# A change to a kernel

A Trainium2 kernel in raw Bass. Each change is traced through the code before it is run; then its result is given, and at the end why.

## The inputs

The reference program's inputs, by name, type and shape:

~~~text
x: float32 [16, 128, 1024]
ctx_4096: float32 [16, 128, 1024]
g_xattn: float32 [1]
g_ffn: float32 [1]
L0_xattn_Wq: float32 [1024, 1024]
L0_xattn_Wk: float32 [1024, 256]
L0_xattn_Wv: float32 [1024, 256]
L0_xattn_Wo: float32 [1024, 1024]
L0_ffn_W_gate: float32 [2752, 1024]
L0_ffn_W_up: float32 [2752, 1024]
L0_ffn_W_down: float32 [1024, 2752]
~~~

## The kernel

This version passes the check below. Parts that the changes do not touch are left out, as marked.

~~~python
from contextlib import ExitStack
import concourse.bass as bass
from concourse import mybir
P = 128
BATCH, SEQ, D = 16, 128, 1024
HEADS, KV_HEADS, HD = 32, 8, 32
GQ = HEADS // KV_HEADS
F = 2752
EPS = 1e-5
SCALE = float(HD) ** -0.5
TOK = 512
NB = TOK // SEQ
NG = BATCH // NB
K8 = D // P
HALF = 512
NH = D // HALF
NQ = D // P
NKV = 2 * KV_HEADS * HD // P
FT = F // P
FR = F - FT * P
NC = NQ + NKV + 2 * FT + 1
WKV, WFF, WMIX = NQ, NQ + NKV, NC - 1
CS = 4
NO = D // P
NR = NO + FT + 1
RS = 4
UNITS = NB * NH * GQ
PAIRS = UNITS // 2
BLOCKS = 4
# ... lines 30 to 36 stand in the diff
ALU = mybir.AluOpType
AX_X = mybir.AxisListType.X
def gated_cross_attention_ffn(nc, x, ctx_t, wc, wr, g_xattn, g_ffn, out):
    with ExitStack() as ctx:
        end = [(nc.sbuf_base + 31) // 32 * 32]
        def at(name, shape, dt, offset):
            return nc.alloc_sbuf_tensor_at(name, shape, dt, offset=offset)
        def sb(name, shape, dt=F32):
            size = 4
            for n in shape[1:]:
                size *= n
            offset = end[0]
# ... lines 49 to 55 stand in the diff
        wr_h, _ = sb("wr_h", [P, RS, D], F32R)
        wr_l, _ = sb("wr_l", [P, RS, D], F32R)
        wr_raw, _ = sb("wr_raw", [P, D])
        kc_h, _ = sb("kc_h", [P, 2, TOK], F32R)
        kc_l, _ = sb("kc_l", [P, 2, TOK], F32R)
        vc_h, _ = sb("vc_h", [P, NB, 2 * P], F32R)
        vc_l, _ = sb("vc_l", [P, NB, 2 * P], F32R)
        qo_h, o_qh = sb("qo_h", [P, 2 * GQ, TOK], F32R)
        qo_l, o_ql = sb("qo_l", [P, 2 * GQ, TOK], F32R)
        h_h = at("h_h", [P, 4, TOK], F32R, o_qh)
        h_l = at("h_l", [P, 4, TOK], F32R, o_ql)
        x1, o_x1 = sb("x1", [P, NB, D])
        pt_h = at("pt_h", [P, 2, 4, 2 * P], F32R, o_x1)
        pt_l = at("pt_l", [P, 2, 4, 2 * P], F32R, o_x1 + 8192)
        xn, o_kb = sb("xn", [P, NB, D])
        kb_h = at("kb_h", [P, NB, HALF], F32R, o_kb)
        kb_l = at("kb_l", [P, NB, HALF], F32R, o_kb + 8192)
        ct_h = at("ct_h", [P, 2, K8, P], F32R, o_kb)
        ct_l = at("ct_l", [P, 2, K8, P], F32R, o_kb + 8192)
        ct_raw, o_vp = sb("ct_raw", [P, 2, K8 * P])
        vp_h = at("vp_h", [P, 2, 4, P], F32R, o_vp)
        vp_l = at("vp_l", [P, 2, 4, P], F32R, o_vp + 4096)
        pb, o_pb = sb("pb", [P, 4, HALF])
# ... lines 79 to 84 stand in the diff
        psum_, _ = sb("psum_", [P, 4, 4])
        rinv, _ = sb("rinv", [P, 4, 4])
        st, _ = sb("st", [P, 2, 12])
        mv, _ = sb("mv", [P, NB, 2])
        ve, _ = sb("ve", [P, NB])
        rstd, _ = sb("rstd", [P, NB])
        mhalf, _ = sb("mhalf", [P, 1])
        gates, _ = sb("gates", [P, 2])
        tg, _ = sb("tg", [P, 2])
        ps = ctx.enter_context(nc.psum_tensor("ps", [P, 8, HALF], F32))
        def sem(name):
            return ctx.enter_context(nc.semaphore(name))
        ident_zero = sem("ident_zero")
        consts = sem("consts")
# ... lines 99 to 104 stand in the diff
        stored = sem("stored")
        wc_hi, wc_lo = sem("wc_hi"), sem("wc_lo")
        wr_hi, wr_lo = sem("wr_hi"), sem("wr_lo")
        ct_hi, ct_lo = sem("ct_hi"), sem("ct_lo")
        q_hi, q_lo = sem("q_hi"), sem("q_lo")
        pt_hi, pt_lo = sem("pt_hi"), sem("pt_lo")
        o_hi, o_lo = sem("o_hi"), sem("o_lo")
        v_hi, v_lo = sem("v_hi"), sem("v_lo")
        k_hi, k_lo = sem("k_hi"), sem("k_lo")
        xt1_hi, xt1_lo = sem("xt1_hi"), sem("xt1_lo")
        xt2_hi, xt2_lo = sem("xt2_hi"), sem("xt2_lo")
        h_hi, h_lo = sem("h_hi"), sem("h_lo")
        wc_used = sem("wc_used")
        o_first = sem("o_first")
        o_done = sem("o_done")
        s_done = sem("s_done")
        pt_done = sem("pt_done")
        pv_done = sem("pv_done")
        kv_done = sem("kv_done")
        kt_done = sem("kt_done")
        xt1_done, xt2_done = sem("xt1_done"), sem("xt2_done")
# ... lines 126 to 132 left out
        exped = sem("exped")
# ... lines 134 to 140 left out
        rs1, rs2 = sem("rs1"), sem("rs2")
        xn1_ready, xn2_ready = sem("xn1_ready"), sem("xn2_ready")
# ... lines 143 to 145 left out
        def wcn(g, i, last):
            return g * NC + (NKV + i - (NKV if last and i >= WFF else 0))
        def used(g, i):
# ... lines 149 to 155 stand in the diff
        block = ctx.enter_context(nc.Block())
# ... lines 157 to 168 stand in the diff
                    sp.wait_ge(ct_lo, G * NB + (b - 1))
                sp.dma_start(ct_raw[:, b % 2, :], src).then_inc(ct_in[b % 2], 16)
            def body(g, last):
                for i in (4, 5):
                    load_wc(g, i, last)
                pos = [6, 7, 8, 9, 10, 11] if not last else [6, 7, 12, 13, 14, 15]
                for n, i in enumerate(pos):
                    load_wc(g, i, last)
                    if n < 4:
                        load_wr(g, n)
                load_wr(g, 4)
# ... lines 180 to 193 stand in the diff
                load_wr(g, 8)
                if not last:
                    for i in (14, 15):
                        load_wc(g, i, last)
                    sp.wait_ge(kv_done, g * NB + 2 * NB)
                    src = x[bass.ds(g * NB + NB, NB), :, :]
                    sp.dma_start(xn[:, :, :], src.rearrange("t p n -> p t n")).then_inc(xn_in, 16)
                with sp.Fori(0, LOOPS) as i:
                    for c in range(4):
                        for n in (16 + 2 * c, 17 + 2 * c):
                            sp.wait_ge(wc_lo, wcn(g, n, last) - 1 + i * 8)
                            sp.dma_start(wc_raw[:, n % 2, :],
                                         wc[bass.ds(i * 8 + n, 1), :, :].rearrange("o p n -> (o p) n")
                                         ).then_inc(wc_in[n % 2], 16)
                        n = 9 + c
                        sp.wait_ge(wr_lo, g * NR + n + i * 4)
                        sp.dma_start(wr_raw[:, :],
                                     wr[bass.ds(i * 4 + n, 1), :, :].rearrange("o p n -> (o p) n")
                                     ).then_inc(wr_in, 16)
                for f in range(4 * LOOPS, FT + 1):
                    for n in (16 + 2 * f, 17 + 2 * f):
                        if n < NC:
                            load_wc(g, n, last)
                        elif n > NC and not last:
                            load_wc(g + 1, n - NC - 1, False)
                    if 9 + f < NR:
                        load_wr(g, 9 + f)
                for t in range(NB):
                    sp.wait_ge(y_free, g * (CHUNKS * YN) + (4 + (CHUNKS - 1) * YN + 2 * t + 2))
# ... lines 223 to 244 stand in the diff
                body(g, False)
            body(NG - 1, True)
            sp.wait_ge(stored, 16 * NB * NG + 1)
        @block.gpsimd
        def _(pool):
# ... lines 250 to 255 left out
            def rsqrt(G, t, mv_ready, per, done, n):
                pool.wait_ge(mv_ready, G * NB + (t + 1))
                pool.sem_inc(passed, 1)
                nc.gpsimd.tensor_scalar(ve[:, t:t + 1], mv[:, t, 1:2], EPS, None, ALU.add).then_inc(ve_ready, 1)
                pool.wait_ge(ve_ready, per)
# ... lines 261 to 267 stand in the diff
                                           else buf[:, :, :, :].bitcast(F32), 0.0)
                ins.then_inc(kb_zero, 1)
                for n in range(UNITS):
                    pool.wait_ge(inverted, g * UNITS + (n + 1))
# ... lines 272 to 274 left out
                for t in range(NB):
                    rsqrt(g, t, mv2, g * (2 * NB) + (NB + t + 1), rs2, None)
# ... lines 277 to 279 left out
            for t in range(NB):
                rsqrt(0, t, mv1, t + 1, rs1, None)
# ... lines 282 to 285 left out
        def _(act):
            def copy(out, in_, scale=1.0):
                return nc.scalar.activation(out, in_, ACT.Copy, scale=scale)
            def split_wc(g, i, last, extra=0, arrived=None):
# ... lines 290 to 297 stand in the diff
                    act.wait_ge(kv_done, G * NB + (b - 1))
                copy(ct_h[:, b % 2, :, :], ct_raw[:, b % 2, :].rearrange("p (k m) -> p k m", k=K8)).then_inc(ct_hi, 1)
            def kv_out(G, b):
                act.wait_ge(kv_done, G * NB + (b + 1))
                if b >= 2:
                    act.wait_ge(kt_done, G * NB + (b - 1))
                copy(kn[:, b % 2, :], ps[:, b % 2, 0:2 * P]).then_inc(k_nat, 1)
                copy(vc_h[:, b, :], ps[:, b % 2, 2 * P:4 * P]).then_inc(v_hi, 1)
            def kt_out(G, b):
                act.wait_ge(kt_done, G * NB + (b + 1))
                copy(kc_h[:, :, b * P:(b + 1) * P],
                     ps[:, 2 + b % 2, 0:2 * P].rearrange("p (a m) -> p a m", a=2)).then_inc(k_hi, 1)
            def xt_out(G, t, h, done, hi, bank):
                act.wait_ge(done, G * 8 + (2 * t + h + 1))
                copy(xt_h[:, 4 * h:4 * h + 4, t * P:(t + 1) * P],
                     ps[:, bank, :].rearrange("p (k m) -> p k m", k=4)).then_inc(hi, 1)
            def q_out(g, i):
                act.wait_ge(wc_used, used(g, i))
                copy(qo_h[:, i, :], ps[:, 6 + i % 2, :], SCALE).then_inc(q_hi, 1)
            def pt_out(g, n):
                m, gi = n // 2, n % 2
                act.wait_ge(pt_done, g * UNITS + (n + 1))
                if m >= 2:
                    act.wait_ge(pv_done, g * PAIRS + (m - 1))
                copy(pt_h[:, m % 2, :, gi * P:(gi + 1) * P],
                     ps[:, 3 + n % 2, :].rearrange("p (j q) -> p j q", j=4)).then_inc(pt_hi, 1)
            def exps(g, n):
# ... lines 325 to 327 left out
                for j in range(4):
                    ins = nc.scalar.activation(pb[:, n % 4, j * P:(j + 1) * P], ps[:, n % 3, j * P:(j + 1) * P],
# ... lines 330 to 332 left out
            def o_out(g, m):
                k, b = m // NB, m % NB
                act.wait_ge(pv_done, g * PAIRS + (m + 1))
                copy(qo_h[:, 2 * k:2 * k + 2, b * P:(b + 1) * P],
                     ps[:, 5, 0:2 * P].rearrange("p (g q) -> p g q", g=2)).then_inc(o_hi, 1)
            def hidden(g, f, fi, iw, last, splits, tail=False):
# ... lines 339 to 341 left out
                if tail:
                    act.wait_ge(up_free, g * (FT + 1) + (FT + 2))
                else:
                    act.wait_ge(up_free, g * (FT + 1) + (f + 1) + fi * 4)
                if tail:
                    nc.scalar.activation(sg[0:FR, s, :], ps[0:FR, 2, :], ACT.Silu)
                    copy(sg[0:FR, 0, :], ps[FR:P, 2, :]).then_inc(gate_free, 1)
# ... lines 349 to 351 left out
                act.wait_ge(up_free, g * (FT + 1) + (f + 3) + fi * 4)
                copy(h_h[0:rows, f % 4, :], hf[0:rows, s, :]).then_inc(h_hi, 1)
            def body(g, last):
                def split_next(i):
                    j = i + 4 if (not last or i < 4) else i + 8
                    split_wc(g, j, last)
                for i in (0, 1):
                    q_out(g, i)
# ... lines 360 to 369 stand in the diff
                    if n % 8 == 4 and k < 3:
                        q_out(g, 2 * k + 2)
                        split_next(2 * k + 2)
# ... lines 373 to 375 left out
                    if n in (2, 6, 10, 14):
                        split_wr(g, n // 4)
# ... lines 378 to 455 stand in the diff
        @block.vector
        def _(dve):
            def minus(out, whole, hi):
                return nc.vector.tensor_tensor(out, whole, hi.bitcast(F32), ALU.subtract)
            def split_wc(g, i, last, extra=0):
                dve.wait_ge(wc_hi, wcn(g, i, last) + 1 + extra)
                minus(wc_l[:, i % CS, :, :], wc_raw[:, i % 2, :].rearrange("p (k m) -> p k m", k=K8),
# ... lines 463 to 469 stand in the diff
                      ct_h[:, b % 2, :, :]).then_inc(ct_lo, 1)
            def v_out(G, b):
                dve.wait_ge(v_hi, G * NB + (b + 1))
                minus(vc_l[:, b, :], ps[:, b % 2, 2 * P:4 * P], vc_h[:, b, :]).then_inc(v_lo, 1)
            def k_out(G, b):
                dve.wait_ge(k_hi, G * NB + (b + 1))
                minus(kc_l[:, :, b * P:(b + 1) * P], ps[:, 2 + b % 2, 0:2 * P].rearrange("p (a m) -> p a m", a=2),
                      kc_h[:, :, b * P:(b + 1) * P]).then_inc(k_lo, 1)
            def xt_out(G, t, h, hi, lo, bank):
                dve.wait_ge(hi, G * 8 + (2 * t + h + 1))
                where = (slice(None), slice(4 * h, 4 * h + 4), slice(t * P, (t + 1) * P))
                minus(xt_l[where], ps[:, bank, :].rearrange("p (k m) -> p k m", k=4), xt_h[where]).then_inc(lo, 1)
            def q_out(g, i):
                dve.wait_ge(q_hi, g * NQ + (i + 1))
                nc.vector.scalar_tensor_tensor(qo_l[:, i, :], ps[:, 6 + i % 2, :], SCALE, qo_h[:, i, :].bitcast(F32),
                                               ALU.mult, ALU.subtract).then_inc(q_lo, 1)
            def build_kb(g, a, b):
                for kb, kc in ((kb_h, kc_h), (kb_l, kc_l)):
                    for j in range(4):
                        rows = slice(j * HD, (j + 1) * HD)
                        ins = nc.vector.tensor_copy(kb[rows, b, j * P:(j + 1) * P],
                                                    kc[rows, a, b * P:(b + 1) * P].bitcast(F32))
                ins.then_inc(kb_built, 1)
            def build_vp(g, m):
                a, b = m // NB // 2, m % NB
                for vp, vc in ((vp_h, vc_h), (vp_l, vc_l)):
                    dst = bass.AP(vp, (m % 2) * 4 * P, [[8 * P, P], [P + HD, 4], [1, HD]])
                    ins = nc.vector.tensor_copy(dst, vc[:, b, a * P:(a + 1) * P].rearrange("p (j d) -> p j d", j=4).bitcast(F32))
# ... lines 498 to 505 left out
            def pt_out(g, n):
                m, gi = n // 2, n % 2
                dve.wait_ge(pt_hi, g * UNITS + (n + 1))
                where = (slice(None), m % 2, slice(None), slice(gi * P, (gi + 1) * P))
                minus(pt_l[where], ps[:, 3 + n % 2, :].rearrange("p (j q) -> p j q", j=4), pt_h[where]).then_inc(pt_lo, 1)
            def o_out(g, m):
                k, b = m // NB, m % NB
                dve.wait_ge(o_hi, g * PAIRS + (m + 1))
                where = (slice(None), slice(2 * k, 2 * k + 2), slice(b * P, (b + 1) * P))
                minus(qo_l[where], ps[:, 5, 0:2 * P].rearrange("p (g q) -> p g q", g=2), qo_h[where]).then_inc(o_lo, 1)
# ... lines 516 to 522 left out
            def normalise(G, t, dst, src, rs, done):
                dve.wait_ge(rs, G * NB + (t + 1))
                nc.vector.tensor_scalar(dst, src, mv[:, t, 0:1], rstd[:, t:t + 1],
                                        ALU.subtract, ALU.mult).then_inc(done, 1)
# ... lines 527 to 545 left out
            def body(g, last):
# ... lines 547 to 557 left out
                    q_out(g, i)
                    split_next(i)
# ... lines 560 to 572 stand in the diff
                        build_kb(g, 1, b)
                    if n < UNITS:
# ... lines 575 to 581 left out
                        split_next(2 * k + 3)
                    if n in (2, 6, 10, 14):
# ... lines 584 to 591 stand in the diff
                    dve.wait_ge(o_done, g * NB + (t + 1))
                    for d in range(NH):
                        place = x1[:, t, d * HALF:(d + 1) * HALF]
                        nc.vector.scalar_tensor_tensor(place, ps[:, 2 * t + d, :], tg[:, 0:1], place,
                                                       ALU.mult, ALU.add).then_inc(x1_add, 1)
                    dve.wait_ge(x1_add, g * YN + (2 * t + 2))
# ... lines 598 to 627 stand in the diff
                for f in range(4 * LOOPS, FT + 1):
                    t = f - 4 * LOOPS
                    if t < NB and not last:
                        if t == 0:
# ... lines 632 to 644 stand in the diff
                    if t == 3:
                        add_y(g, 8, 0)
                        add_y(g, 9, 0)
                if not last:
# ... lines 649 to 689 stand in the diff
        @block.tensor
        def _(pe):
# ... lines 692 to 695 left out
            def column_tile(out, i, ks):
                s = i % CS
                for k in ks:
                    ins = three(out, wc_h[:, s, k, :], wc_l[:, s, k, :], xt_h[:, k, :], xt_l[:, k, :],
                                k == 0, k == K8 - 1)
                return ins
            def q_tile(g, i, ks):
                if ks[0] == 0:
                    pe.wait_ge(wc_lo, wcn(g, i, False) + 1)
                    if i >= 2:
                        pe.wait_ge(q_lo, g * NQ + (i - 1))
                ins = column_tile(ps[:, 6 + i % 2, :], i, ks)
                if ks[-1] == K8 - 1:
                    ins.then_inc(wc_used, 1)
# ... lines 710 to 719 left out
            def transpose_p(g, n):
                pe.wait_ge(normed, g * UNITS + (n + 1))
                if n >= 2:
                    pe.wait_ge(pt_lo, g * UNITS + (n - 1))
                for j in range(4):
                    ins = pe.transpose(ps[:, 3 + n % 2, j * P:(j + 1) * P], pb[:, n % 4, j * P:(j + 1) * P], ident[:, :])
                ins.then_inc(pt_done, 1)
            def weigh_values(g, m):
                pe.wait_ge(pt_lo, g * UNITS + (2 * m + 2))
                pe.wait_ge(vp_built, g * PAIRS + (m + 1))
                if m >= 1:
                    pe.wait_ge(o_lo, g * PAIRS + m)
                for j in range(4):
                    ins = three(ps[:, 5, 0:2 * P], vp_h[:, m % 2, j, :], vp_l[:, m % 2, j, :],
                                pt_h[:, m % 2, j, :], pt_l[:, m % 2, j, :], j == 0, j == 3)
                ins.then_inc(pv_done, 1)
            def o_part(e, t, d):
                toks, cols = slice(t * P, (t + 1) * P), slice(d * HALF, (d + 1) * HALF)
                return three(ps[:, 2 * t + d, :], qo_h[:, e, toks], qo_l[:, e, toks],
                             wr_h[:, e % RS, cols], wr_l[:, e % RS, cols], e == 0, e == NO - 1)
# ... lines 740 to 755 left out
            def xt(src, h, bank, done):
                for c in range(4):
                    k = 4 * h + c
                    ins = pe.transpose(ps[:, bank, c * P:(c + 1) * P], src[:, k * P:(k + 1) * P], ident[:, :])
# ... lines 760 to 767 left out
            def down(g, c, fi):
                rows = [P, FR if c == CHUNKS - 1 else P]
                pe.wait_ge(wr_lo, g * NR + (NO + 2 * c + 2) + fi * 4)
                pe.wait_ge(h_lo, g * (FT + 1) + (2 * c + 2) + fi * 4)
                for idx in range(YN):
# ... lines 773 to 775 left out
                    for u in range(2):
                        s, r = (2 * c + u) % 4, rows[u]
                        ins = three(ps[:, 4 + idx % 4, :], h_h[0:r, s, toks], h_l[0:r, s, toks],
                                    wr_h[0:r, s, cols], wr_l[0:r, s, cols], u == 0, u == 1)
                    ins.then_inc(y_done, 1)
            def body(g, last):
                pe.wait_ge(xt1_lo, g * 8 + 8)
                pe.wait_ge(y_free, g * (CHUNKS * YN) + 4)
                for i in (0, 1):
                    q_tile(g, i, range(K8))
                for n in range(STEPS):
                    k, r = n // 8, n % 8
                    if k < 3 and r < 7:
                        lo, hi = r * 16 // 7, (r + 1) * 16 // 7
                        for i in range(2):
# ... lines 791 to 808 stand in the diff
                        if t == 0:
                            pe.wait_ge(wr_lo, g * NR + (e + 1))
                        for d in range(NH):
                            ins = o_part(e, t, d)
                    ins.then_inc(o_done, 1)
                G = g + 1
                def xt2(t):
                    pe.wait_ge(xn2_ready, g * NB + (t + 1))
                    for h in range(2):
                        if t < 2:
                            pe.wait_ge(x1_add, g * YN + (6 + 2 * t))
                        else:
                            pe.wait_ge(xt2_lo, g * 8 + (2 * (t - 2) + h + 1))
                        xt(xn2[:, t % 2, :], h, 4 + 2 * (t % 2) + h, xt2_done)
                if not last:
                    pe.wait_ge(wc_lo, wcn(g, WKV + 3, False) + 1)
                    pe.wait_ge(x1_add, g * YN + 2)
                    kv(G, 0)
                    kv(G, 1)
# ... lines 828 to 841 stand in the diff
                    for t in range(NB):
                        xt2(t)
                pe.wait_ge(xt2_lo, g * 8 + 8)
# ... lines 845 to 855 left out
                pe.wait_ge(wc_lo, wcn(g, WMIX, last) + 1)
                pe.wait_ge(gate_free, g * (FT + 1) + (FT + 1))
                column_tile(ps[:, 2, :], WMIX, range(K8)).then_inc(wc_used, 1)
                if not last:
                    for t in range(NB):
                        pe.wait_ge(xn1_ready, g * NB + (NB + t + 1))
                        for h in range(2):
                            q = 2 * t + h
                            if q == 0:
                                pe.wait_ge(up_free, g * (FT + 1) + (FT + 1))
                            elif q == 1:
                                pe.wait_ge(gate_free, g * (FT + 1) + (FT + 2))
                            elif q == 2:
                                pe.wait_ge(up_free, g * (FT + 1) + (FT + 2))
                            elif q == 3:
                                pe.wait_ge(gate_free, g * (FT + 1) + (FT + 3))
                            else:
                                pe.wait_ge(xt1_lo, g * 8 + (8 + q - 3))
                            xt(xn[:, t, :], h, (3, 0, 1, 2)[q % 4], xt1_done)
                down(g, CHUNKS - 1, 0)
            def xt1_first(t):
                pe.wait_ge(xn1_ready, t + 1)
                for h in range(2):
                    if t >= 2:
                        pe.wait_ge(xt1_lo, 2 * (t - 2) + h + 1)
                    xt(x1[:, t, :], h, 4 + 2 * (t % 2) + h, xt1_done)
            pe.wait_ge(consts, 1)
            pe.wait_ge(wc_lo, NKV)
            kv(0, 0)
# ... lines 885 to 898 stand in the diff
def kernel(x, ctx_4096, g_xattn, g_ffn, L0_xattn_Wq, L0_xattn_Wk, L0_xattn_Wv, L0_xattn_Wo,
           L0_ffn_W_gate, L0_ffn_W_up, L0_ffn_W_down):
# ... lines 901 to 903 left out
    def columns(w):
        n = w.shape[1] // P
        return w.reshape(K8, P, n, P).transpose(2, 1, 0, 3).reshape(n, P, K8 * P)
# ... lines 907 to 913 left out
    wc = np.concatenate([columns(heads(wq)), columns(np.concatenate([wk, wv], axis=1)), ffn, mix], axis=0)
    wo_rows = heads(wo.T).T.reshape(NO, P, D)
    wd_rows = np.concatenate([wd, np.zeros((P - FR, D), wd.dtype)], axis=0).reshape(FT + 1, P, D)
    wr = np.concatenate([wo_rows, wd_rows], axis=0)
    ctx_t = np.asarray(ctx_4096).reshape(BATCH, SEQ, K8, P).transpose(0, 3, 2, 1).reshape(BATCH, P, K8 * SEQ)
# ... lines 919 to 930 left out
~~~

## The check

Each version is built for the chip and then run in the instruction-level simulator with its race detector on. The run must end, and the outputs must be finite and agree with the reference within bounds. A version can fail by a data race, a semaphore race, a deadlock, NaN or inf, wrong values, a read of memory that it has not written, or a refusal by the build. The simulator fills memory that was never written with NaN and refuses most reads of bytes that still belong to an earlier tile. The race detector takes semaphore waits and drains, with what follows from them, as order. Queue order serves between TensorE's matmuls and transposes, except in the row-tile case below; on another engine it does not order a compute instruction's write after an earlier compute instruction's read, whatever the distance. It also counts as data races, when nothing orders them, two engines on one PSUM bank and 32-partition quadrant, reads included; two matmuls from different row tiles of one tiling mode into one bank and quadrant; and two Pool instructions in which different Q7 cores both read or both write the same 16 partitions, the cores being counted from each operand's start partition. A wait on an engine's compute instruction covers its earlier compute instructions. Most reads of SBUF or PSUM bytes last written under another tensor's name are refused, padding included.

## Change 1, to the kernel above

~~~diff
--- before.py
+++ after.py
@@ -30,7 +30,7 @@
 CHUNKS = (FT + 1) // 2
 YN = NB * NH
 LOOPS = 4
-STEPS = UNITS + 3
+STEPS = UNITS + 5
 F32 = mybir.dt.float32
 F32R = mybir.dt.float32r
 ACT = mybir.ActivationFunctionType
@@ -49,7 +49,8 @@
             end[0] += (size + 31) // 32 * 32
             return at(name, shape, dt, offset), offset
         xt_h, _ = sb("xt_h", [P, K8, TOK], F32R)
-        xt_l, _ = sb("xt_l", [P, K8, TOK], F32R)
+        xt_l, o_xl = sb("xt_l", [P, K8, TOK], F32R)
+        kv_raw = at("kv_raw", [P, NKV, K8 * P], F32, o_xl)
         wc_h, _ = sb("wc_h", [P, CS, K8, P], F32R)
         wc_l, _ = sb("wc_l", [P, CS, K8, P], F32R)
         wc_raw, _ = sb("wc_raw", [P, 2, K8 * P])
@@ -79,6 +80,7 @@
         xn2 = at("xn2", [P, 2, D], F32, o_pb)
         sg = at("sg", [P, 2, HALF], F32, o_pb)
         hf = at("hf", [P, 2, HALF], F32, o_pb + 4096)
+        wo_raw = at("wo_raw", [P, 2, D], F32, o_pb)
         kn, _ = sb("kn", [P, 2, 2 * P])
         ident, _ = sb("ident", [P, P])
         nmx, _ = sb("nmx", [P, 4, 4])
@@ -99,6 +101,8 @@
         gates_in = sem("gates_in")
         wc_in = [sem("wc_in0"), sem("wc_in1")]
         wr_in = sem("wr_in")
+        wo_in = [sem("wo_in0"), sem("wo_in1")]
+        kv_in = [sem(f"kv_in{i}") for i in range(NKV)]
         ct_in = [sem("ct_in0"), sem("ct_in1")]
         x1_in = sem("x1_in")
         xn_in = sem("xn_in")
@@ -149,7 +153,7 @@
             return g * (NC - NKV) + (i + 1 - (NKV if i >= WFF else 0))
         def wc_arrived(g, i, last):
             per = (NC + 1) // 2 if i % 2 == 0 else NC // 2
-            before = 2 + i // 2 - (NKV // 2 if last and i >= WFF else 0)
+            before = i // 2 - (NKV // 2 if last and i >= WFF else 0)
             return g * (16 * per) + 16 * (before + 1)
         def ct_arrived(G, b):
             return G * 32 + 16 * (b // 2 + 1)
@@ -157,12 +161,11 @@
         @block.sync
         def _(sp):
             def load_wc(g, i, last, src=None):
-                if not (isinstance(g, int) and g == -1):
-                    sp.wait_ge(wc_lo, wcn(g, i, last) - (0 if i == 0 else 1))
+                sp.wait_ge(wc_lo, wcn(g, i, last) - (0 if i == 0 else 1))
                 sp.dma_start(wc_raw[:, i % 2, :], wc[i] if src is None else src).then_inc(wc_in[i % 2], 16)
             def load_wr(g, i, src=None):
                 if i > 0:
-                    sp.wait_ge(wr_lo, g * NR + i)
+                    sp.wait_ge(wr_lo, g * NR + (i if i != 7 else 5))
                 sp.dma_start(wr_raw[:, :], wr[i] if src is None else src).then_inc(wr_in, 16)
             def load_ct(G, b, src):
                 if b >= 2:
@@ -180,14 +183,16 @@
                 if not last:
                     for i in (12, 13):
                         load_wc(g, i, last)
+                sp.wait_ge(pt_done, g * UNITS + UNITS)
+                for i in (5, 6):
+                    sp.dma_start(wo_raw[:, i - 5, :], wr[i]).then_inc(wo_in[i - 5], 16)
                 sp.wait_ge(pv_done, g * PAIRS + PAIRS)
                 if not last:
                     for b in range(2):
                         load_ct(g + 1, b, ctx_t[bass.ds(g * NB + (NB + b), 1), :, :].rearrange("o p n -> (o p) n"))
                 src = x[g * NB:(g + 1) * NB] if last else x[bass.ds(g * NB, NB), :, :]
                 sp.dma_start(x1[:, :, :], src.rearrange("t p n -> p t n")).then_inc(x1_in, 16)
-                for i in (5, 6, 7):
-                    load_wr(g, i)
+                load_wr(g, 7)
                 if not last:
                     for b in range(2, NB):
                         load_ct(g + 1, b, ctx_t[bass.ds(g * NB + (NB + b), 1), :, :].rearrange("o p n -> (o p) n"))
@@ -223,22 +228,17 @@
                     dst = out[g * NB + t] if last else out[bass.ds(g * NB + t, 1), :, :].rearrange("o p n -> (o p) n")
                     sp.dma_start(dst, x1[:, t, :]).then_inc(stored, 16)
             sp.sem_inc(stored, 1)
+            load_ct(0, 0, ctx_t[0])
+            for i in range(NKV):
+                sp.dma_start(kv_raw[:, i, :], wc[WKV + i]).then_inc(kv_in[i], 16)
+            load_ct(0, 1, ctx_t[1])
+            sp.dma_start(x1[:, :, :], x[0:NB].rearrange("t p n -> p t n")).then_inc(xn_in, 16)
             sp.dma_start(gates[:, 0:1], bass.AP(g_xattn.tensor, 0, [[0, P], [1, 1]])).then_inc(gates_in, 16)
             sp.dma_start(gates[:, 1:2], bass.AP(g_ffn.tensor, 0, [[0, P], [1, 1]])).then_inc(gates_in, 16)
-            load_ct(0, 0, ctx_t[0])
-            load_wc(-1, WKV, False)
-            load_wc(-1, WKV + 1, False)
-            load_ct(0, 1, ctx_t[1])
-            sp.wait_ge(wc_lo, 1)
-            sp.dma_start(wc_raw[:, 0, :], wc[WKV + 2]).then_inc(wc_in[0], 16)
-            sp.wait_ge(wc_lo, 2)
-            sp.dma_start(wc_raw[:, 1, :], wc[WKV + 3]).then_inc(wc_in[1], 16)
-            sp.dma_start(x1[:, :, :], x[0:NB].rearrange("t p n -> p t n")).then_inc(xn_in, 16)
+            for i in range(2):
+                sp.dma_start(wc_raw[:, i, :], wc[i]).then_inc(wc_in[i], 16)
             load_ct(0, 2, ctx_t[2])
             load_ct(0, 3, ctx_t[3])
-            load_wc(0, 0, False)
-            sp.wait_ge(wc_lo, 4)
-            sp.dma_start(wc_raw[:, 1, :], wc[1]).then_inc(wc_in[1], 16)
             for i in (2, 3):
                 load_wc(0, i, False)
             with sp.Fori(0, NG - 1) as g:
@@ -261,7 +261,7 @@
                 nc.gpsimd.tensor_tensor(rstd[:, t:t + 1], ve[:, t:t + 1], mhalf[:, :], ALU.pow).then_inc(done, 1)
             def body(g, last):
                 pool.wait_ge(xt1_done, g * 8 + 8)
-                pool.wait_ge(ct_lo, g * NB + NB)
+                pool.wait_ge(kv_done, g * NB + NB)
                 pool.sem_inc(passed, 1)
                 for buf in (kb_h, kb_l, vp_h, vp_l):
                     ins = nc.gpsimd.memset(buf[:, :, :].bitcast(F32) if buf in (kb_h, kb_l)
@@ -290,8 +290,12 @@
                 act.wait_ge(wc_in[i % 2], wc_arrived(g, i, last) + extra)
                 copy(wc_h[:, i % CS, :, :], wc_raw[:, i % 2, :].rearrange("p (k m) -> p k m", k=K8)).then_inc(wc_hi, 1)
             def split_wr(g, i, extra=0):
-                act.wait_ge(wr_in, g * (16 * NR) + 16 * (i + 1) + extra)
-                copy(wr_h[:, i % RS, :], wr_raw[:, :]).then_inc(wr_hi, 1)
+                if i in (5, 6):
+                    act.wait_ge(wo_in[i - 5], g * 16 + 16)
+                    copy(wr_h[:, i % RS, :], wo_raw[:, i - 5, :]).then_inc(wr_hi, 1)
+                else:
+                    act.wait_ge(wr_in, g * (16 * (NR - 2)) + 16 * (i + 1 if i < 5 else i - 1) + extra)
+                    copy(wr_h[:, i % RS, :], wr_raw[:, :]).then_inc(wr_hi, 1)
             def split_ct(G, b):
                 act.wait_ge(ct_in[b % 2], ct_arrived(G, b))
                 if b >= 2:
@@ -360,10 +364,10 @@
                     split_next(i)
                 act.wait_ge(stored, g * (16 * NB) + 1)
                 for n in range(STEPS + 1):
-                    if n >= 5 and n % 2 == 1:
-                        o_out(g, (n - 5) // 2)
-                    if 2 <= n < UNITS + 2:
-                        pt_out(g, n - 2)
+                    if n >= 7 and n % 2 == 1:
+                        o_out(g, (n - 7) // 2)
+                    if 3 <= n < UNITS + 3:
+                        pt_out(g, n - 3)
                     if n < UNITS:
                         exps(g, n)
                     k = n // 8
@@ -378,78 +382,90 @@
                 for e in range(4):
                     act.wait_ge(o_first, g * 4 + (e + 1))
                     split_wr(g, 4 + e)
-                    if e < 2 and not last:
-                        split_ct(g + 1, e)
+                    if e in (1, 2) and not last:
+                        split_ct(g + 1, e - 1)
                 G = g + 1
-                if not last:
+                def xt2(t):
+                    for h in range(2):
+                        xt_out(g, t, h, xt2_done, xt2_hi, 4 + 2 * (t % 2) + h)
+                if last:
+                    for t in range(NB):
+                        xt2(t)
+                else:
                     kv_out(G, 0)
                     split_ct(G, 2)
                     kv_out(G, 1)
                     split_ct(G, 3)
                     kt_out(G, 0)
-                for t in range(NB):
-                    for h in range(2):
-                        if t == NB - 1 and h == 0 and not last:
-                            for i in range(WFF, WFF + 4):
-                                act.wait_ge(kv_done, g * NB + 2 * NB)
-                                split_wc(g, i, last)
-                            kt_out(G, 3)
-                        xt_out(g, t, h, xt2_done, xt2_hi, 4 + 2 * (t % 2) + h)
-                    if t < 2 and not last:
-                        kv_out(G, t + 2)
-                        kt_out(G, t + 1)
+                    xt2(0)
+                    xt2(1)
+                    kv_out(G, 2)
+                    kt_out(G, 1)
+                    xt2(2)
+                    xt2(3)
+                    kv_out(G, 3)
+                    split_wc(g, WFF, last)
+                    split_wc(g, WFF + 1, last)
+                    kt_out(G, 2)
+                    kt_out(G, 3)
+                    split_wc(g, WFF + 2, last)
+                    split_wc(g, WFF + 3, last)
                 with act.Fori(0, LOOPS) as i:
                     for c in range(4):
                         def splits(c=c):
+                            split_wr(g, 8 + c, i * 64)
                             split_wc(g, 16 + 2 * c, last, i * 64)
                             act.wait_ge(wc_used, used(g, 13 + 2 * c) + i * 8)
                             split_wc(g, 17 + 2 * c, last, i * 64)
-                            split_wr(g, 8 + c, i * 64)
                         hidden(g, c, i, (WFF + 2 * c,), last, splits)
                 for f in range(4 * LOOPS, FT + 1):
                     def splits(f=f):
+                        split_wr(g, 8 + f)
                         for u in range(2):
                             n = 16 + 2 * f + u
                             if u and f < FT:
                                 act.wait_ge(wc_used, used(g, 13 + 2 * f))
                             if n < NC:
                                 split_wc(g, n, last)
-                            elif n > NC and not last:
+                            elif n > NC and f < FT and not last:
                                 split_wc(g + 1, n - NC - 1, False)
-                        split_wr(g, 8 + f)
                     hidden(g, f, 0, (WFF + 2 * f,), last, splits, tail=f == FT)
                 if not last:
                     for t in range(NB):
                         for h in range(2):
                             xt_out(G, t, h, xt1_done, xt1_hi, (3, 0, 1, 2)[(2 * t + h) % 4])
+                    split_wc(G, 2, False)
+                    split_wc(G, 3, False)
+            split_ct(0, 0)
+            for i in range(NKV):
+                act.wait_ge(kv_in[i], 16)
+                copy(wc_h[:, i, :, :], kv_raw[:, i, :].rearrange("p (k m) -> p k m", k=K8)).then_inc(wc_hi, 1)
+            split_ct(0, 1)
             act.wait_ge(gates_in, 32)
             nc.scalar.activation(tg[:, :], gates[:, :], ACT.Tanh).then_inc(tg_ready, 1)
             act.wait_ge(tg_ready, 1)
             copy(tg[:, :], tg[:, :]).then_inc(gate_free, 2)
-            split_ct(0, 0)
-            for i in range(2):
-                act.wait_ge(wc_in[i], 16)
-                copy(wc_h[:, i, :, :], wc_raw[:, i, :].rearrange("p (k m) -> p k m", k=K8)).then_inc(wc_hi, 1)
-            split_ct(0, 1)
-            for i in range(2):
-                act.wait_ge(wc_in[i], 32)
-                copy(wc_h[:, 2 + i, :, :], wc_raw[:, i, :].rearrange("p (k m) -> p k m", k=K8)).then_inc(wc_hi, 1)
+            def xt1(t):
+                for h in range(2):
+                    xt_out(0, t, h, xt1_done, xt1_hi, 4 + 2 * (t % 2) + h)
             kv_out(0, 0)
             split_ct(0, 2)
             kv_out(0, 1)
             split_ct(0, 3)
             kt_out(0, 0)
-            for t in range(NB):
-                for h in range(2):
-                    if t == NB - 1 and h == 0:
-                        for i in range(4):
-                            act.wait_ge(kv_done, NB)
-                            split_wc(0, i, False)
-                        kt_out(0, 3)
-                    xt_out(0, t, h, xt1_done, xt1_hi, 4 + 2 * (t % 2) + h)
-                if t < 2:
-                    kv_out(0, t + 2)
-                    kt_out(0, t + 1)
+            xt1(0)
+            xt1(1)
+            kv_out(0, 2)
+            kt_out(0, 1)
+            xt1(2)
+            xt1(3)
+            kv_out(0, 3)
+            split_wc(0, 0, False)
+            split_wc(0, 1, False)
+            kt_out(0, 2)
+            kt_out(0, 3)
+            split_wc(0, 2, False)
+            split_wc(0, 3, False)
             with act.Fori(0, NG - 1) as g:
                 body(g, False)
             body(NG - 1, True)
@@ -463,7 +479,8 @@
                       wc_h[:, i % CS, :, :]).then_inc(wc_lo, 1)
             def split_wr(g, i, extra=0):
                 dve.wait_ge(wr_hi, g * NR + (i + 1) + extra)
-                minus(wr_l[:, i % RS, :], wr_raw[:, :], wr_h[:, i % RS, :]).then_inc(wr_lo, 1)
+                raw = wo_raw[:, i - 5, :] if i in (5, 6) else wr_raw[:, :]
+                minus(wr_l[:, i % RS, :], raw, wr_h[:, i % RS, :]).then_inc(wr_lo, 1)
             def split_ct(G, b):
                 dve.wait_ge(ct_hi, G * NB + (b + 1))
                 minus(ct_l[:, b % 2, :, :], ct_raw[:, b % 2, :].rearrange("p (k m) -> p k m", k=K8),
@@ -560,13 +577,13 @@
                 for n in range(STEPS + 1):
                     if n < UNITS:
                         row_max(g, n)
-                    if n >= 5 and n % 2 == 1:
-                        m = (n - 5) // 2
+                    if n >= 7 and n % 2 == 1:
+                        m = (n - 7) // 2
                         o_out(g, m)
                         if m + 2 < PAIRS:
                             build_vp(g, m + 2)
-                    if 2 <= n < UNITS + 2:
-                        pt_out(g, n - 2)
+                    if 3 <= n < UNITS + 3:
+                        pt_out(g, n - 3)
                     if n >= 11 and n % 2 == 1 and n <= 17:
                         b = (n - 11) // 2
                         dve.wait_ge(s_done, g * UNITS + (8 + 2 * b + 2))
@@ -584,8 +601,8 @@
                         split_wr(g, n // 4)
                 for e in range(4):
                     split_wr(g, 4 + e)
-                    if e < 2 and not last:
-                        split_ct(g + 1, e)
+                    if e in (1, 2) and not last:
+                        split_ct(g + 1, e - 1)
                 G = g + 1
                 dve.wait_ge(x1_in, g * 16 + 16)
                 for t in range(NB):
@@ -598,30 +615,39 @@
                     stats(g, t, x1, st2, mv2)
                     if t < 2:
                         normalise(g, t, xn2[:, t % 2, :], x1[:, t, :], rs2, xn2_ready)
-                if not last:
+                def xt2(t):
+                    for h in range(2):
+                        xt_out(g, t, h, xt2_hi, xt2_lo, 4 + 2 * (t % 2) + h)
+                    if t < 2:
+                        normalise(g, t + 2, xn2[:, t % 2, :], x1[:, t + 2, :], rs2, xn2_ready)
+                if last:
+                    for t in range(NB):
+                        xt2(t)
+                else:
                     v_out(G, 0)
                     split_ct(G, 2)
                     v_out(G, 1)
                     split_ct(G, 3)
                     k_out(G, 0)
-                for t in range(NB):
-                    for h in range(2):
-                        if t == NB - 1 and h == 0 and not last:
-                            for i in range(WFF, WFF + 4):
-                                split_wc(g, i, last)
-                            k_out(G, 3)
-                        xt_out(g, t, h, xt2_hi, xt2_lo, 4 + 2 * (t % 2) + h)
-                    if t < 2:
-                        normalise(g, t + 2, xn2[:, t % 2, :], x1[:, t + 2, :], rs2, xn2_ready)
-                        if not last:
-                            v_out(G, t + 2)
-                            k_out(G, t + 1)
+                    xt2(0)
+                    xt2(1)
+                    v_out(G, 2)
+                    k_out(G, 1)
+                    xt2(2)
+                    xt2(3)
+                    v_out(G, 3)
+                    split_wc(g, WFF, last)
+                    split_wc(g, WFF + 1, last)
+                    k_out(G, 2)
+                    k_out(G, 3)
+                    split_wc(g, WFF + 2, last)
+                    split_wc(g, WFF + 3, last)
                 with dve.Fori(0, LOOPS) as i:
                     for c in range(4):
                         def splits(c=c):
+                            split_wr(g, 8 + c, i * 4)
                             split_wc(g, 16 + 2 * c, last, i * 8)
                             split_wc(g, 17 + 2 * c, last, i * 8)
-                            split_wr(g, 8 + c, i * 4)
                         hidden(g, c, i, last, splits)
                     add_y(g, 0, i)
                     add_y(g, 1, i)
@@ -632,13 +658,13 @@
                             dve.wait_ge(xn_in, g * 16 + 32)
                         stats(G, t, xn, st1, mv1)
                     def splits(f=f):
+                        split_wr(g, 8 + f)
                         for u in range(2):
                             n = 16 + 2 * f + u
                             if n < NC:
                                 split_wc(g, n, last)
-                            elif n > NC and not last:
+                            elif n > NC and f < FT and not last:
                                 split_wc(g + 1, n - NC - 1, False)
-                        split_wr(g, 8 + f)
                     hidden(g, f, 0, last, splits, tail=f == FT)
                     if t < NB and not last:
                         normalise(G, t, xn[:, t, :], xn[:, t, :], rs1, xn1_ready)
@@ -649,41 +675,47 @@
                     for t in range(NB):
                         for h in range(2):
                             xt_out(G, t, h, xt1_hi, xt1_lo, (3, 0, 1, 2)[(2 * t + h) % 4])
+                    split_wc(G, 2, False)
+                    split_wc(G, 3, False)
                 add_y(g, 10, 0)
             nc.vector.memset(st[:, 0, :], 0.0).then_inc(up_free, 2)
             nc.vector.memset(st[:, 1, :], 0.0).then_inc(y_free, 4)
             dve.wait_ge(up_free, 2)
             dve.wait_ge(y_free, 4)
+            split_ct(0, 0)
+            for i in range(NKV):
+                dve.wait_ge(wc_hi, i + 1)
+                minus(wc_l[:, i, :, :], kv_raw[:, i, :].rearrange("p (k m) -> p k m", k=K8),
+                      wc_h[:, i, :, :]).then_inc(wc_lo, 1)
+            split_ct(0, 1)
             dve.wait_ge(gate_free, 2)
-            split_ct(0, 0)
-            for i in range(2):
-                dve.wait_ge(wc_hi, i + 1)
-                minus(wc_l[:, i, :, :], wc_raw[:, i, :].rearrange("p (k m) -> p k m", k=K8), wc_h[:, i, :, :]).then_inc(wc_lo, 1)
-            split_ct(0, 1)
-            for i in range(2):
-                dve.wait_ge(wc_hi, i + 3)
-                minus(wc_l[:, 2 + i, :, :], wc_raw[:, i, :].rearrange("p (k m) -> p k m", k=K8), wc_h[:, 2 + i, :, :]).then_inc(wc_lo, 1)
             dve.wait_ge(xn_in, 16)
             for t in range(NB):
                 stats(0, t, x1, st1, mv1)
                 if t > 0:
                     normalise(0, t - 1, x1[:, t - 1, :], x1[:, t - 1, :], rs1, xn1_ready)
+            def xt1(t):
+                for h in range(2):
+                    xt_out(0, t, h, xt1_hi, xt1_lo, 4 + 2 * (t % 2) + h)
+            normalise(0, 3, x1[:, 3, :], x1[:, 3, :], rs1, xn1_ready)
             v_out(0, 0)
             split_ct(0, 2)
             v_out(0, 1)
             split_ct(0, 3)
             k_out(0, 0)
-            normalise(0, 3, x1[:, 3, :], x1[:, 3, :], rs1, xn1_ready)
-            for t in range(NB):
-                for h in range(2):
-                    if t == NB - 1 and h == 0:
-                        for i in range(4):
-                            split_wc(0, i, False)
-                        k_out(0, 3)
-                    xt_out(0, t, h, xt1_hi, xt1_lo, 4 + 2 * (t % 2) + h)
-                if t < 2:
-                    v_out(0, t + 2)
-                    k_out(0, t + 1)
+            xt1(0)
+            xt1(1)
+            v_out(0, 2)
+            k_out(0, 1)
+            xt1(2)
+            xt1(3)
+            v_out(0, 3)
+            split_wc(0, 0, False)
+            split_wc(0, 1, False)
+            k_out(0, 2)
+            k_out(0, 3)
+            split_wc(0, 2, False)
+            split_wc(0, 3, False)
             with dve.Fori(0, NG - 1) as g:
                 body(g, False)
             body(NG - 1, True)
@@ -791,18 +823,30 @@
                             ks = [w - 8 * i for w in range(lo, hi) if w // 8 == i]
                             if ks:
                                 q_tile(g, 2 * k + 2 + i, ks)
+                    if k == 3:
+                        if r == 0:
+                            pe.wait_ge(wr_lo, g * NR + 4)
+                            pe.wait_ge(o_lo, g * PAIRS + PAIRS // 2)
+                            pe.wait_ge(q_lo, g * NQ + NQ)
+                        o_part(r // NH, NB - 1, r % NH)
+                    if n > UNITS:
+                        if n == UNITS + 1:
+                            pe.wait_ge(exped, g * UNITS + UNITS)
+                        for w in (2 * (n - UNITS - 1), 2 * (n - UNITS - 1) + 1):
+                            o_part(w // NH, 0, w % NH)
                     if n < UNITS:
                         scores(g, n)
-                    if 2 <= n < UNITS + 2:
-                        transpose_p(g, n - 2)
-                    if n >= 4 and n % 2 == 0:
-                        weigh_values(g, (n - 4) // 2)
+                    if 3 <= n < UNITS + 3:
+                        transpose_p(g, n - 3)
+                    if n >= 6 and n % 2 == 0:
+                        weigh_values(g, (n - 6) // 2)
+                for e in range(4):
+                    for d in range(NH):
+                        o_part(e, 1, d)
                 pe.wait_ge(o_lo, g * PAIRS + PAIRS)
-                pe.wait_ge(wr_lo, g * NR + 4)
                 for e in range(4):
-                    for t in range(NB):
-                        for d in range(NH):
-                            ins = o_part(e, t, d)
+                    for d in range(NH):
+                        ins = o_part(e, 2, d)
                     ins.then_inc(o_first, 1)
                 for t in range(NB):
                     for e in range(4, NO):
@@ -828,14 +872,14 @@
                     pe.wait_ge(x1_add, g * YN + 4)
                     kt(G, 0)
                     xt2(0)
+                    xt2(1)
                     kv(G, 2)
                     kt(G, 1)
-                    xt2(1)
+                    xt2(2)
+                    xt2(3)
                     kv(G, 3)
                     kt(G, 2)
-                    xt2(2)
                     kt(G, 3)
-                    xt2(3)
                     pe.wait_ge(v_lo, g * NB + 2 * NB)
                     pe.wait_ge(k_lo, g * NB + 2 * NB)
                 else:
@@ -885,14 +929,14 @@
             kv(0, 1)
             kt(0, 0)
             xt1_first(0)
+            xt1_first(1)
             kv(0, 2)
             kt(0, 1)
-            xt1_first(1)
+            xt1_first(2)
+            xt1_first(3)
             kv(0, 3)
             kt(0, 2)
-            xt1_first(2)
             kt(0, 3)
-            xt1_first(3)
             with pe.Fori(0, NG - 1) as g:
                 body(g, False)
             body(NG - 1, True)
~~~

### Trace

1. Hunks in order.
- STEPS goes from 35 to 37.
- kv_raw is laid on xt_l, wo_raw on pb; new wo_in and kv_in semaphores.
- wc_arrived loses its offset 2.
- SP: load_wr(7) waits for 5; wo_raw loads; new start-up loads.
- Pool waits for kv_done instead of ct_lo.
- ACT and DVE: split_wr sources, lags of 3 and 7, split_ct one e later, k/v/xt order, wr split first, wc tiles 2 and 3 split after xt_out.
- PE: early o_part into banks 6, 7, then 0, 1; lags; o_first; kv/kt/xt order.

2. Bytes. kv_raw is 4·1024·4 = 16384 B, and xt_l is 8·512·4 = 16384. wo_raw is 8192, and pb is 4·512·4 = 8192. Both fit, and each is filled by DMA under its own name before it is read.

3. Can DVE write xt_l while kv_raw is still read? ACT's reads increment wc_hi, and DVE's own reads increment wc_lo. PE does `pe.wait_ge(wc_lo, NKV)` before any xt1_first. DVE's xt_out waits for xt1_hi, which follows xt1_done. The cycle through PE orders both readers.

4. wo_raw over pb. SP waits for pt_done g·32+32, so all 32 transposes have read pb, and each had waited for normed. The next overwrite is xn2 in normalise(g, 0). Before it DVE waits for o_done g·4+1; PE raised that after `pe.wait_ge(wr_lo, g * NR + (e + 1))` up to e=7, so both splits of rows 5 and 6 are finished. The write after read on DVE has a semaphore path.

5. wr_in counts. Loads per group are 0..4, 7, 8, then 9..24, then 25..29: 5+2+16+5 = 28 = NR-2. The wait for i=4 is 80, for i=7 it is 96, for i=8 it is 112, for i=29 it is 448. load_wr(7) needs wr_lo 5, the split of 4, the raw buffer's last user. wo_in rises by 16 each group, and `g * 16 + 16` matches.

6. wc_in counts. Tile 0 needs 16, tile 2 needs 32, and tile 0 of group 1 needs 16·28+16, as 28 even tiles precede it. In the last group tiles 8..11 are skipped and two per parity are subtracted. load_wc(0,2) waits for wc_lo 5 (tile 0 split), load_wc(0,3) for 6. Tiles 0 and 1 are the first writes of wc_raw.

7. Pipeline. PE at n does transpose n-3 and weighs m=(n-6)/2; n=34 gives transpose 31 and n=36 gives m=15. ACT and DVE reach n=37, so o_out 15 runs. For m=5, weigh is at n=16; it needs pt_lo 12 (DVE step 14), vp_built 6 (build_vp(5) at step 13) and o_lo 5 (step 15). Each comes from a step whose scores PE has already issued, so no cycle forms.
   Is pb slot n%4 free at exps(n)? ACT's pt_out(n-3) comes first and waits for pt_done n-2, which includes transpose n-4. For nmx, DVE's pt_out(n-4), at step n-1, waited on an ACT instruction issued after exps(n-2), so exps(n-4) is covered.

8. Early output tiles. At n=24 PE waits for wr_lo 4 (splits at n=2..14), o_lo 8 and q_lo 8. o_lo 8 means m=0..7, hence slots 0..3 of qo for every b. q_lo 8 frees banks 6 and 7 from both readers; the last q tile ends at n=22. r=0..7 runs e=0..3, d=0,1 for t=3, and start comes only at e=0.
   At n=33 the wait is exped 32, so exps for scores 30 and 31 in banks 0 and 1 have ended, and row_max precedes each exp. n=33..36 covers w=0..7. exped's increment is left out; the wait fits one per unit.
   t=1 uses banks 2, 3 after weigh 15 waited for pt_lo 32, so bank 3 is free, as is bank 2 through exped. t=2 uses banks 4, 5 after o_lo 16. o_first follows t=2, the last user of rows 0..3, so split 4 into slot 0 is safe. The o_done loop then adds e=4..7 to all eight banks.

9. ct splits. ACT and DVE agree: wr 4, wr 5, ct 0, wr 6, ct 1, wr 7. SP issues ct 0 and 1 after pv_done 16, and ct 2 needs only ct_lo. kb is dead by then.

10. Reordered kv/kt/xt. PE: kv0, kv1, kt0, xt0, xt1, kv2, kt1, xt2, xt3, kv3, kt2, kt3. ACT's kv_out(2) needs kt_done 1, kv_out(3) needs kt_done 2; kt(3) uses what kv_out(3) copied. PE xt(3) needs xn2_ready 4, made after DVE's xt2(1), and PE's xt2(1) is earlier. No cycle.
    split_wc of the next slots 0, 1 follows kv_out(3), whose kv_done wait covers the last reader of all four slots. Tiles 14 and 15 load after wr 8, whose wait needs split 7, already done. Both orders on ACT and DVE match.

11. Does Pool's memset still have cover? In the start-up xt1_done 8 no longer implies kv(0,3). `pool.wait_ge(kv_done, g * NB + NB)` supplies it, covering ct_h, ct_l and, via ct_lo, ct_raw.

12. xt1_lo 8 formerly followed k_out(3) too; now k_out comes later. Could scores or transpose 0 hit bank 2 or 3 early? At n=0 q_tile(0,2) first waits for wc_lo 7, and DVE issues that split after k_out(3); a wait covers earlier instructions. DVE's waits before build_kb are left out; the printed lines show no missing one.

13. FFN splits. split_wr(8+f) now precedes the up-tile wait. Row 12 at f=4 takes row 8's slot. The first wc split in the same closure already needs the gate tile used, so PE has reached gate f=4. DVE's `add_y(g, 0, i)`, `add_y(g, 1, i)` after four f place the downs in the earlier iteration; PE's own loop is left out.
    Tiles 2 and 3 of the next group follow hidden f=21, where WMIX in slot 2 is used. SP loads them after tiles 0 and 1 split at f=20, and nothing before the deferred splits needs them. f=21 loads complete before SP's store waits.

14. The riskiest new access is o_part into banks 6 and 7 while attention runs; the q_lo, o_lo and wr_lo waits at n=24 close it. The remaining doubt is in left-out lines (exped, build_kb, the PE FFN loop). No fault was followed to a failure, so the forecast is a pass.

Verdict before the run: it passes the check (chance of passing: 83 in 100).

### Result

The version passed the check.

## Why change 1 passed

A near version failed with a data race:

~~~text
PsumBankConflict: PSUM bank conflict (core 0): Activation READ(ps) and the earlier PE WRITE(ps) both use PSUM bank 5, partitions 0-31, and nothing orders them: the earlier instruction is PE instruction #804 and engine Activation is only synchronized with PE instructions through #792.
Prior Instruction I-5867 :  PE Matmult out=[dt.float32@ps_set+2560:[[4096, 128], [1, 512]]] in=[dt.float32r@wr_h_55_set+512:[[4096, 128], [1, 512]], dt.float32r@qo_l_63_set+256:[[4096, 128], [1, 128]]] start_tensor_calc=False stop_tensor_calc=False tile_size=(128, 128) tile_position=(0, 0)  update:S[o_first]++1
[cut]
~~~

From that version to this one (the hunks that bear on the fault; 9 others are left out):

~~~diff
--- before.py
+++ after.py
@@ -833,9 +842,11 @@
                         weigh_values(g, (n - 6) // 2)
                 for e in range(4):
-                    for t in range(1, NB - 1):
-                        for d in range(NH):
-                            ins = o_part(e, t, d)
+                    for d in range(NH):
+                        o_part(e, 1, d)
+                pe.wait_ge(o_lo, g * PAIRS + PAIRS)
+                for e in range(4):
+                    for d in range(NH):
+                        ins = o_part(e, 2, d)
                     ins.then_inc(o_first, 1)
-                pe.wait_ge(o_lo, g * PAIRS + PAIRS)
                 for t in range(NB):
                     for e in range(4, NO):
~~~

The easiest place to break was PSUM bank 5. `weigh_values(g, 15)` writes it at n=36, and ACT's `o_out` and then DVE's `o_out` read it. The early output tile t=2, d=1 writes `ps[:, 2 * t + d, :]`, the same bank.

ACT's wait on `pv_done` orders its read after `weigh_values`. It does not hold back PE's next matmul. Here `pe.wait_ge(o_lo, g * PAIRS + PAIRS)` stands before the t=2 loop, and DVE raises `o_lo` only after its own read, which waited on ACT's `o_hi`.

The near version ran t=1 and t=2 in one loop, with that wait after it. The message names PE #804, output `ps_set+2560` = 5·512, stationary operand `qo_l` at offset 256 = 2·128, moving operand `wr_h` at offset 512, update `o_first`: `o_part(0, 2, 1)`. The ACT reader is not named; it is likely `o_out(g, 15)`. ACT was synchronized through #792. The twelve matmuls to #804 fit four o_parts of three, which would make #792 the one carrying `pv_done`.

Bank 4 is free through `pt_lo` 32, and t=1 in banks 2 and 3 needs no full `o_lo`. The deciding rule, one engine at a time per bank and quadrant unless ordered, is in the message and the Trainium skill's PSUM page.

On a chip. No chip run of this version is shown, and a pass in the simulator leaves that open.

The trace in hindsight. The forecast was right. Step 8 decided it: "t=2 uses banks 4, 5 after o_lo 16" is the exact order the near version lacked. Step 14 named banks 6 and 7 as riskiest; the near run broke at bank 5, which step 8 had closed.

One false statement, step 13: "f=21 loads complete before SP's store waits". SP only issues those loads there; it never waits on `wc_in`, and ACT does so in its deferred splits.

Left-out lines carried `exped` and the `nmx` argument (steps 7 and 8), the DVE waits before `build_kb` (12), and the gate-tile wait and PE's FFN loop (13). The pass settles these for the checker only.

To carry over. When output matmuls are moved forward into PSUM banks that an attention pipeline still uses, list for each bank its last reader on every other engine and find a PE wait that follows that read. A reader's wait on the producer's semaphore does not protect the bank from PE's next write.
